# A change to a kernel

A Trainium2 kernel in raw Bass. Each change is traced through the code before it is run; then its result is given, and at the end why.

## The inputs

From the reference program:

~~~python
kernel_name = 'mk_decoder_preln_d1_seqx_r4_ae3bd0'
~~~

The reference program's inputs, by name, type and shape:

~~~text
x: float32 [8, 256, 256]
ctx_1024: float32 [8, 77, 256]
mask_BxSxS2_bk1: bool [8, 256, 77]
L0_attn_W_q: float32 [256, 256]
L0_attn_W_k: float32 [256, 256]
L0_attn_W_v: float32 [256, 256]
L0_attn_W_o: float32 [256, 256]
L0_xattn_W_Q: float32 [256, 1024]
L0_xattn_W_K: float32 [256, 1024]
L0_xattn_W_V: float32 [256, 1024]
L0_xattn_W_O: float32 [1024, 256]
L0_ffn_W_fc: float32 [1024, 256]
L0_ffn_b_fc: float32 [1024]
L0_ffn_A_fc: float32 [16, 256]
L0_ffn_B_fc: float32 [1024, 16]
L0_ffn_W_proj: float32 [256, 1024]
L0_ffn_b_proj: float32 [256]
L0_ffn_A_proj: float32 [16, 1024]
L0_ffn_B_proj: float32 [256, 16]
~~~

## The kernel

This version passes the check below. Parts that the changes do not touch are left out, as marked.

~~~python
from contextlib import ExitStack
import numpy as np
import concourse.bass as bass
from concourse import mybir
P = 128
F32 = mybir.dt.float32
F32R = mybir.dt.float32r
BF16 = mybir.dt.bfloat16
U8 = mybir.dt.uint8
ALU = mybir.AluOpType
ACT = mybir.ActivationFunctionType
AX_X = mybir.AxisListType.X
# ... lines 13 to 18 left out
def decoder_layer(nc, x, ctxT, mask, wqT, wkT, wvT, woT, wQT, wK, wV, wO, wfcT, bfc, Afc, BfcT,
# ... lines 20 to 23 left out
    H = 16
    DH = D // H
    HH = H // 2
# ... lines 27 to 30 left out
    DX = XD // H
# ... lines 32 to 35 left out
    QUAD = 4 * S2
    ROWS2 = H * S2
# ... lines 38 to 43 left out
    with ExitStack() as ctx:
        def sb(name, shape, dt=F32):
            return ctx.enter_context(nc.sbuf_tensor(name, shape, dt))
        def sem(name):
            return ctx.enter_context(nc.semaphore(name))
        bank = ctx.enter_context(nc.psum_tensor("banks", [P, 8, 512], F32))
        def halves(b, w=W):
            return bank[:, b, :].rearrange("p (a n) -> p a n", n=w)
        ident = sb("ident", [P, P])
        ident_bf = sb("ident_bf", [P, P], BF16)
# ... lines 54 to 80 left out
        rc_a = sb("rc_a", [P, QT, H])
        q_stack = sb("q_stack", [P, HH, T], F32R)
        k_stack = sb("k_stack", [P, HH, T], F32R)
        v_aug = sb("v_aug", [P, QT, H, 32])
# ... lines 85 to 139 left out
        trig_ld, const_ld, const_ok = sem("trig_ld"), sem("const_ld"), sem("const_ok")
# ... lines 141 to 160 left out
        s_ps, s_max = sem("s_ps"), sem("s_max")
# ... lines 162 to 222 left out
        def ck_low(b, k, g):
            at = slice(g % 2 * QUAD, (g % 2 + 1) * QUAD)
            if last_element(b):
                return (rot_f[k][:, 0:2 * QUAD] if g > 1 else stacks_f[k][:, ROWS2:ROWS2 + 2 * QUAD])[:, at]
# ... lines 227 to 238 left out
        def _(sp):
# ... lines 240 to 282 left out
            def stacks(n, half):
# ... lines 284 to 292 left out
                for w, (stack, pieces, one) in enumerate(((q_stack, 0, 2 * DH), (k_stack, DH, 0))):
                    rows = rot_dram[w].rearrange("c j (i g p) t -> p (c j i) g t", g=HH, p=2)
                    for p in range(2):
                        at = 64 * p + pieces
                        sp.dma_start(stack[at:at + 2 * DH, part, :].bitcast(F32),
                                     rows[p, :, part]).then_inc(stack_ld[half], 16)
                        at = 64 * p + one
                        sp.dma_start(stack[at:at + DH, part, :].bitcast(F32),
# ... lines 301 to 306 left out
            def shifts(a):
                sp.wait_ge(mT_ok, a + 1)
                sp.sem_inc(waited_sp, 1)
                for p in range(2):
                    sp.dma_start(q_stack[64 * p + SQ:64 * p + SX, :, :].bitcast(F32),
                                 mnegT[p * H:(p + 1) * H, :].bitcast(F32)).then_inc(shift_ld, 16)
# ... lines 313 to 414 left out
        def _(pool):
            pool.memset(ident[:], 0.0)
            pool.memset(causal_qk[:], 0.0).then_inc(const_ok, 1)
            pool.wait_ge(const_ok, 1)
            pool.affine_select(out=ident[:], in_=ident[:], compare_op=ALU.not_equal, fill=1.0, base=0,
                               pattern=[[-1, P]], channel_multiplier=1).then_inc(const_ok, 1)
            pool.affine_select(out=causal_qk[:, 1, :], in_=causal_qk[:, 1, :], compare_op=ALU.is_ge, fill=NEG, base=0,
                               pattern=[[-1, P]], channel_multiplier=1).then_inc(const_ok, 1)
            pool.wait_ge(const_ok, 2)
            pool.tensor_copy(ident_bf[:], ident[:]).then_inc(const_ok, 1)
            pool.memset(x2[:, 1, :], 0.0).then_inc(rows_zero, 1)
            pool.memset(half_a[:], -0.5)
            pool.memset(v_aug[:], 0.0).then_inc(const_ok, 1)
            pool.wait_ge(const_ok, 5)
            pool.memset(v_aug[:, :, :, DH:DH + 1], 1.0).then_inc(const_ok, 1)
            pool.memset(k_stack[:].bitcast(F32), 1.0).then_inc(const_ok, 1)
# ... lines 431 to 610 left out
        def _(pe):
# ... lines 612 to 617 left out
            def keys(m):
# ... lines 619 to 623 left out
                at = 3 + 2 * ((5 * m - 2) % 2) if m else 3
                for half in range(2):
                    for k in range(KD):
                        mm = product(bank[:, at + half, 0:HS], both(wk2, slice(None), k, slice(m * P, m * P + P)),
# ... lines 628 to 630 left out
            def fold(m, k):
# ... lines 632 to 636 left out
                for half in range(2):
                    if k == 0:
                        if m > 0:
                            pe.wait_ge(fold_ok[1], 2 * m - 1 + half)
                        at = 3 + 2 * ((5 * m + 1 + half) % 2)
                    else:
                        if half == 0:
                            pe.wait_ge(fold_ok[0], 2 * m + 2)
                        elif m + 1 < XM:
                            pe.wait_ge(kx_hi, m + 2)
                            pe.wait_ge(kx_lo, m + 2)
                        at = 3 + 2 * ((5 * m + 4 + half) % 2)
                    for first_, last_, i, j in ((True, False, 0, 0), (False, False, 0, 1), (False, True, 1, 0)):
                        for p in range(2):
                            rows = slice(64 * p, 64 * p + DX)
                            mm = pe.matmul(bank[:, at + p, 0:HS], wq2[i][rows, m, k * P:(k + 1) * P],
                                           kT[m % 2][j][rows, half * HS:(half + 1) * HS], start=first_, stop=last_,
                                           skip_group_check=True)
                    mm.then_inc(fold_ps, 1)
            def values2(t):
                if t == 0:
                    pe.wait_ge(w_lo[WV_W], 1)
                    for k in range(KD):
                        pe.wait_ge(fold_ok[k], 2 * XM)
                rows = min(P, NS - t * P)
                for half in range(2):
                    n = 2 * t + half
                    if n >= 4:
                        pe.wait_ge(vx_ok, n - 3)
                    for k in range(KD):
                        mm = product(bank[0:rows, 3 + n % 4, :], both(ctx_s, slice(None), k, slice(t * P, t * P + rows)),
                                     both(wfc, slice(None), k, slice(half * 512, (half + 1) * 512)),
                                     k == 0, k == KD - 1)
                    mm.then_inc(vx_ps, 1)
            def gather_largest(n):
                pe.wait_ge(wmax_ok[n], 1)
                if n == 0:
                    pe.wait_ge(lora_add, 4)
                pe.transpose(bank[0:32, 7, 0:P], wmax[:, n, 0:1].broadcast_to([P, 32]), ident[:]).then_inc(wmax_ps[n], 1)
            def spread_largest(n):
                pe.wait_ge(wmax_ok[n], 2)
                pe.transpose(bank[:, 7, 0:32], wmax[0:32, n, 1:2].broadcast_to([32, P]), ident[0:32, 0:32]).then_inc(wmax_ps[n], 1)
            def lora_down(c):
                if c == 0:
                    pe.wait_ge(wstep[1], 1)
                    pe.wait_ge(lora_ld, 16 * 2)
                    pe.wait_ge(lora_rows_ld, 16 * 5)
                else:
                    pe.wait_ge(lora_add, c)
                for j in range(2):
                    m = 2 * c + j
                    mm = pe.matmul(bank[:, 7, j * D:(j + 1) * D], lora_a[:, m * P:(m + 1) * P], x2[:, 1, :],
                                   start=True, stop=True)
                mm.then_inc(down_ps, 1)
            def transpose_a(a):
                if a == 0:
                    pe.wait_ge(const_ok, 7)
                pe.wait_ge(xn_a_ok, a + 1)
                if a == 1:
                    pe.wait_ge(trig, 2)
                if not (a < 2):
                    pe.wait_ge(att_ok, a - 1)
                for k in range(KD):
                    for q in range(QT):
                        mm = pe.transpose(bank[:, 1, k * T + q * P:k * T + (q + 1) * P],
                                          xn_a[:, q, k * P:(k + 1) * P], ident[:])
                mm.then_inc(xaT_ps, 1)
            def project(a, w):
                if w == 0:
                    pe.wait_ge(xaT_hi, a + 1)
                    pe.wait_ge(xaT_lo, a + 1)
                    if a == 0:
                        pe.wait_ge(w_lo[QKV_W], 1)
                    else:
                        pe.wait_ge(v_ok, a)
                for j in range(2):
                    for k in range(KD):
                        mm = product(halves(2 - w)[:, j, :],
                                     both(wqkv, slice(None), k, slice(w * D + j * P, w * D + (j + 1) * P)),
                                     both(xaT, slice(None), k), k == 0, k == KD - 1)
                mm.then_inc(qk_ps, 1)
            def project_v(a):
                pe.wait_ge(trig, 2 * a + 1)
                for q in range(QT):
                    for k in range(KD):
# ... lines 722 to 727 stand in the diff
                    pe.wait_ge(trig, 2 * rotated)
                    if a > 0:
                        pe.wait_ge(x1_ok, a)
                elif g == 1:
                    pe.wait_ge(v_ok, a + 1)
                    pe.wait_ge(s_max, H * a + 1)
                else:
                    if g == HH // 2:
                        pe.wait_ge(stack_ld[1], 16 * STACK_DMAS * (a + 1))
                    pe.wait_ge(s_max, H * a + 2 * g - 1)
                banks = ((2 * g) % 3, (2 * g + 1) % 3)
                for q in (1, 0):
                    for p in range(2):
                        rows = slice(64 * p, 64 * p + SQ)
                        keys_q = (q + 1) * P
                        mm = pe.matmul(halves(banks[p])[:, 1 - q, 0:keys_q], q_stack[rows, g, q * P:(q + 1) * P],
# ... lines 744 to 749 stand in the diff
                                      mneg_s[:, 1 - q].rearrange("p a c h -> p (a c h)").bitcast(F32), ident[:])
                mm.then_inc(mT_ps, 1)
            def shifted(a, g):
                if g == 0:
                    pe.wait_ge(shift_ld, 16 * 2 * (a + 1))
                ring, bk = shifted_banks(a, g)
                if g >= ring:
                    pe.wait_ge(p_ok, HH * a + g + 1 - ring)
                for k in (1, 0):
                    for p in range(2):
                        rows = slice(64 * p, 64 * p + SX)
                        mm = pe.matmul(halves(bk + p)[:, 1 - k, k * P:T], k_stack[rows, g, k * P:(k + 1) * P],
                                       q_stack[rows, g, k * P:T], start=(k == 1), stop=(k == 0), skip_group_check=True)
                mm.then_inc(st_ps, 1)
            def weigh(a, g):
                pe.wait_ge(causal_ok, HH * a + 2 * g + 2)
                if g == 0:
                    pe.wait_ge(v_ok, a + 1)
                if g == 2:
                    pe.wait_ge(u_ok, 2 * a + 1)
                dst = halves(2)[:, g % 2, :]
                for j in range(4):
                    pe.matmul(dst[32 * j:32 * j + 32, :], v_aug[:, 0, 4 * g + j, :],
                              probs[:, (4 * g + j) % 8, P:3 * P], start=True, stop=False, skip_group_check=True)
                for j in range(4):
                    mm = pe.matmul(dst[32 * j:32 * j + 32, P:T], v_aug[:, 1, 4 * g + j, :],
                                   probs[:, (4 * g + j) % 8, 0:P], start=False, stop=True, skip_group_check=True)
                mm.then_inc(pv_ps, 1)
            def turn_a(a):
                pe.wait_ge(u_ok, 2 * a + 2)
                for q in range(QT):
                    for g in range(4):
                        mm = pe.transpose(bank[:, q, g * P:(g + 1) * P], unnorm[:, g, q * P:(q + 1) * P], ident[:])
                mm.then_inc(ut_ps, 1)
            def turn_back_a(a):
                pe.wait_ge(att_ok, a + 1)
                for k in range(KD):
                    for q in range(QT):
                        mm = pe.transpose(bank[:, 0, k * T + q * P:k * T + (q + 1) * P],
                                          attn[:, q, k * P:(k + 1) * P], ident[:])
                mm.then_inc(atT_ps, 1)
            def output_a(a):
                pe.wait_ge(att_hi, a + 1)
                pe.wait_ge(att_lo, a + 1)
                if a == 0:
                    pe.wait_ge(w_lo[WO_W], 1)
                for q in range(QT):
                    for k in range(KD):
                        mm = product(halves(0)[:, q, :], both(attn_s, slice(None), k, slice(q * P, (q + 1) * P)),
                                     both(wo, slice(None), k), k == 0, k == KD - 1)
                mm.then_inc(o_ps, 1)
            def transpose_b(b, n):
                pe.wait_ge(xn_b_ok, norm_index(b, n) + 1)
                if n == 0 and b == 0:
                    pe.wait_ge(vx_ok, 2 * VT)
                elif n == 0 and not last_element(b):
                    pe.wait_ge(gl_ok, 4 * b - 3)
                elif n == 1 and last_element(b):
                    pe.wait_ge(y_ok, b)
                for k in range(KD):
                    for q in range(QT):
                        mm = pe.transpose(bank[:, turned_bank(b, n), k * T + q * P:k * T + (q + 1) * P],
                                          xn_b[:, q, k * P:(k + 1) * P], ident[:])
                mm.then_inc(xbT_ps, 1)
            def scores2(b, g):
                pe.wait_ge(ck_hi, 4 * b + g + 1)
                pe.wait_ge(ck_lo, 4 * b + g + 1)
                if g == 0:
                    pe.wait_ge(xbT_hi, norm_index(b, 0) + 1)
                    pe.wait_ge(xbT_lo, norm_index(b, 0) + 1)
                    pe.wait_ge(mask_ok, b + 1)
                    if not last_element(b):
                        pe.wait_ge(gl_ok, 4 * b)
                else:
                    pe.wait_ge(sub_ok, 4 * b + g)
                at = scores2_bank(b)
                for q in range(QT):
                    pe.matmul(bank[:, at + q, 0:QUAD], ident_bf[:], mask_bf[:, q].rearrange("p a s -> p (a s)"),
                              start=True, stop=False)
                for q in range(QT):
                    for k in range(KD):
                        mm = product(bank[:, at + q, 0:QUAD], both(normed(b), slice(None), k, slice(q * P, (q + 1) * P)),
                                     (ck_high(b, k, g), ck_low(b, k, g)), False, k == KD - 1)
                mm.then_inc(s2_ps, 1)
            def transpose2(b, g):
# ... lines 835 to 837 left out
                for c in range(2):
                    for p in range(2):
                        for q in range(QT):
                            at = (q * 4 + 2 * c + p) * S2
                            width = min(P, 8 * S2 - at)
                            mm = pe.transpose(bank[0:width, 5 + c, p * T + q * P:p * T + (q + 1) * P],
                                              sc2[g % 2].rearrange("p q a s -> p (q a s)")[:, at:at + width], ident[:])
                mm.then_inc(t2_ps, 1)
            def weigh2(b, g):
# ... lines 847 to 849 left out
                for c in range(2):
                    for j in range(4):
                        col = (2 * g + c) * P + 32 * j
                        mm = pe.matmul(halves(5)[32 * j:32 * j + 32, c, :], v2w[:, col:col + 32],
                                       cross_weights(b)[:, 2 * c + j // 2, :], start=True, stop=True, skip_group_check=True)
                mm.then_inc(c2_ps, 1)
            def output2(b, g):
# ... lines 857 to 864 left out
                for c in range(2):
                    m = 2 * g + c
                    for q in range(QT):
                        mm = product(halves(output2_bank(b))[:, q, :], both(c2, slice(None), c, slice(q * P, (q + 1) * P)),
                                     both(wo2, slice(None), m), m == 0 and q == 0, m == XM - 1,
                                     skip_group_check=True)
                mm.then_inc(o2_ps, 1)
            def narrow(b):
# ... lines 873 to 876 left out
                for k in range(KD):
                    for piece in range(2):
                        mm = pe.matmul(bank[:, 7, 0:T], up_a[:, k, :], normed(b)[piece][:, k, :],
                                       start=(k == 0 and piece == 0), stop=(k == KD - 1 and piece == 1))
                mm.then_inc(up_ps, 1)
            def hidden(b, g):
# ... lines 883 to 890 left out
                for c in range(2):
                    m = 2 * g + c
                    for k in range(KD):
                        for piece in range(2):
                            pe.matmul(halves(hidden_bank(b, g))[:, c, :], wfc[0][:, k, m * P:(m + 1) * P], normed(b)[piece][:, k, :],
                                      start=(c == 0 and k == 0 and piece == 0), stop=False, skip_group_check=True)
# ... lines 897 to 900 left out
                for c in range(2):
                    m = 2 * g + c
                    mm = pe.matmul(halves(hidden_bank(b, g))[:, c, :], up_b[:, m * P:(m + 1) * P], up_x[:], start=False, stop=True,
                                   skip_group_check=True)
                mm.then_inc(fc_ps, 1)
            def project_down(b, g):
# ... lines 907 to 909 left out
                for c in range(2):
                    m = 2 * g + c
                    for q in range(QT):
                        mm = product(halves(7)[:, q, :], both(hid, slice(None), m, slice(q * P, (q + 1) * P)),
                                     both(wpj, slice(None), m), m == 0 and q == 0, m == FM - 1,
                                     skip_group_check=True)
# ... lines 916 to 1207 left out
        def _(act):
# ... lines 1209 to 1215 left out
            def keys(m):
# ... lines 1217 to 1219 left out
                at = 3 + 2 * ((5 * m - 2) % 2) if m else 3
                copy(kT[m % 2][0].rearrange("p (h n) -> p h n", h=2), bank[:, at:at + 2, 0:HS], kx_hi)
            def fold(m, half):
# ... lines 1223 to 1226 left out
                at = 3 + 2 * ((5 * m + 1 + half) % 2)
                copy(folded(i, half), bank[:, at:at + 2, 0:HS].rearrange("p a (b s) -> p b a s", s=S2), fold_ok[0])
            def values2(t):
# ... lines 1230 to 1232 left out
                for half in range(2):
                    n = 2 * t + half
                    act.wait_ge(vx_ps, n + 1)
                    act.activation(v_stage[t][0:rows, half * 512:(half + 1) * 512], bank[0:rows, 3 + n % 4, :],
# ... lines 1237 to 1239 left out
            def xaT_part(a):
                act.wait_ge(xaT_ps, a + 1)
                act.wait_ge(v_ps, a)
                copy(xaT[0][:].rearrange("p k t -> p (k t)"), bank[:, 1, :], xaT_hi)
            def values(a):
                act.wait_ge(v_ps, a + 1)
                act.wait_ge(pv_ps, 4 * a)
                copy(v_aug[:, :, :, 0:DH], halves(2).rearrange("p q (h d) -> p q h d", h=H), v_ok)
# ... lines 1248 to 1252 left out
            def maxima(a):
                act.wait_ge(mT_ps, a + 1)
                act.wait_ge(shift_ld, 32 * a)
                copy(mnegT[:], bank[0:32, 0, 0:T], mT_ok)
            def exponentials(a, g, rotated):
# ... lines 1258 to 1266 left out
                act.activation(probs[:, n:n + 2, :], bank[:, bk:bk + 2, P:4 * P], ACT.Exp,
# ... lines 1268 to 1273 left out
            def attention_hi(a):
                act.wait_ge(atT_ps, a + 1)
                copy(attn_s[0].rearrange("p k t -> p (k t)"), bank[:, 0, :], att_hi)
            def xbT_part(b, n):
# ... lines 1278 to 1282 left out
                copy(normed(b)[0][:].rearrange("p k t -> p (k t)"), bank[:, turned_bank(b, n), :], xbT_hi)
# ... lines 1284 to 1294 left out
            def probabilities2(b, g):
# ... lines 1296 to 1302 left out
                copy(cross_weights(b).rearrange("p (c a) t -> p c (a t)", c=2), bank[:, 5:7, :], p2T_ok)
# ... lines 1304 to 1307 left out
            def narrow(b):
                act.wait_ge(up_ps, b + 1)
                act.wait_ge(fc_ps, 4 * b)
                copy(up_x[:], bank[:, 7, 0:T], up_hi)
# ... lines 1312 to 1545 left out
        def _(dve):
# ... lines 1547 to 1554 left out
            def largest_of_all(n):
                dve.wait_ge(wmax_ps[n], 1)
                dve.tensor_reduce(wmax[0:32, n, 1:2], bank[0:32, 7, 0:P], AX_X, ALU.max).then_inc(wmax_ok[n], 1)
            def scale(n, k):
                dve.wait_ge(wmax_ps[n], 2)
                dve.tensor_scalar(wscale[:, n:n + 1], bank[:, 7, 0:1], 1.0 / QMAX, None, ALU.mult).then_inc(wstep[n], 1)
# ... lines 1561 to 1589 left out
            def narrow_lo(b):
                dve.wait_ge(up_hi, b + 1)
                low(up_x[32:64, :], bank[32:64, 7, 0:T], up_x[32:64, :], up_lo)
            def add_lora(n, k, c):
# ... lines 1594 to 1596 left out
                dve.scalar_tensor_tensor(out=w, in0=bank[:, 7, :], scalar=LORA_SCALE, in1=w,
# ... lines 1598 to 1603 left out
            def keys(m):
                dve.wait_ge(kx_hi, m + 1)
                at = 3 + 2 * ((5 * m - 2) % 2) if m else 3
                low(kT[m % 2][1].rearrange("p (h n) -> p h n", h=2), bank[:, at:at + 2, 0:HS],
                    kT[m % 2][0].rearrange("p (h n) -> p h n", h=2), kx_lo)
            def fold(m, half):
# ... lines 1610 to 1613 left out
                at = 3 + 2 * ((5 * m + 4 + half) % 2)
                dve.tensor_copy(folded(i, half), bank[:, at:at + 2, 0:HS].rearrange("p a (b s) -> p b a s", s=S2)) \
# ... lines 1616 to 1645 left out
            def xaT_part(a):
                dve.wait_ge(xaT_hi, a + 1)
                low(xaT[1][:].rearrange("p k t -> p (k t)"), bank[:, 1, :],
# ... lines 1649 to 1664 left out
            def maxima(a, h):
                if h == 0:
                    dve.wait_ge(m_split, 2 * a)
                    if a == 0:
                        dve.wait_ge(const_ok, 3)
# ... lines 1670 to 1672 left out
                for q in (1, 0):
                    keys_q = (q + 1) * P
                    scores_q = bank[:, h % 3, (1 - q) * 2 * P:(1 - q) * 2 * P + keys_q]
# ... lines 1676 to 1679 left out
                last.then_inc(s_max, 1)
            def split_max(a):
                dve.wait_ge(s_max, H * a + H)
# ... lines 1683 to 1686 left out
            def attention(a):
                dve.wait_ge(ut_ps, a + 1)
                u = bank[:, 0:QT, :].rearrange("p q (h e) -> p q h e", h=H)
                dve.reciprocal(rc_a[:], u[:, :, :, DH]).then_inc(rca_ok, 1)
                dve.wait_ge(rca_ok, a + 1)
                for q in range(QT):
                    last = dve.tensor_tensor(attn[:, q, :].rearrange("p (h d) -> p h d", h=H), u[:, q, :, 0:DH],
                                             rc_a[:, q].rearrange("p h -> p h ()").broadcast_to([P, H, DH]), ALU.mult)
                last.then_inc(att_ok, 1)
            def attention_lo(a):
                dve.wait_ge(att_hi, a + 1)
                low(attn_s[1].rearrange("p k t -> p (k t)"), bank[:, 0, :],
# ... lines 1699 to 1718 left out
            def xbT_part(b, n):
                dve.wait_ge(xbT_hi, norm_index(b, n) + 1)
                low(normed(b)[1][:].rearrange("p k t -> p (k t)"), bank[:, turned_bank(b, n), :],
                    normed(b)[0][:].rearrange("p k t -> p (k t)"), xbT_lo)
            def softmax2(b, g):
                r = g % 2
                at = scores2_bank(b)
                dve.wait_ge(s2_ps, 4 * b + g + 1)
                ps = bank[:, at:at + QT, 0:QUAD].rearrange("p q (a s) -> p q a s", s=S2)
# ... lines 1728 to 2044 left out
def kernel(x, ctx_1024, mask_BxSxS2_bk1, L0_attn_W_q, L0_attn_W_k, L0_attn_W_v, L0_attn_W_o, L0_xattn_W_Q,
# ... lines 2046 to 2049 left out
    H = 16
    nb, tokens, d = x.shape
    hw = d // H
    def rotary_order(w):
        w = np.asarray(w).reshape(H // 2, 2, hw // 2, 2, d)
        return w.transpose(4, 3, 2, 0, 1).reshape(d, d)
    cos, sin = rotary_tables(tokens, hw, H)
# ... lines 2057 to 2078 left out
~~~

## The check

Each version is built for the chip and then run in the instruction-level simulator with its race detector on. The run must end, and the outputs must be finite and agree with the reference within bounds. A version can fail by a data race, a semaphore race, a deadlock, NaN or inf, wrong values, a read of memory that it has not written, or a refusal by the build. The simulator fills memory that was never written with NaN and refuses most reads of bytes that still belong to an earlier tile.

## Change 1, to the kernel above

~~~diff
--- before.py
+++ after.py
@@ -722,6 +722,11 @@
                         mm = product(halves(2)[:, q, :], both(xaT, slice(None), k, slice(q * P, (q + 1) * P)),
                                      both(wqkv, slice(None), k, slice(2 * D, 3 * D)), k == 0, k == KD - 1)
                 mm.then_inc(v_ps, 1)
+            def keep_busy(at, n):
+                pe.wait_ge(const_ok, 7)
+                for _ in range(n):
+                    pe.matmul(bank[:, at, 3 * P:4 * P], ident_bf[:], ident_bf[:], start=False, stop=False,
+                              skip_group_check=True)
             def scores(a, g, rotated):
                 if g == 0:
                     pe.wait_ge(stack_ld[0], 16 * STACK_DMAS * (a + 1))
@@ -744,6 +749,7 @@
                                        k_stack[rows, g, 0:keys_q], start=(q == 1), stop=(q == 0), skip_group_check=True)
                 mm.then_inc(s_ps, 1)
             def transpose_max(a):
+                keep_busy((H - 1) % 3, 12)
                 pe.wait_ge(m_split, 2 * a + 2)
                 for q in range(QT):
                     mm = pe.transpose(bank[0:32, 0, q * P:(q + 1) * P],
~~~

### Trace

1. The diff, hunk by hunk.
- Hunk 1 adds `keep_busy(at, n)` on the PE stream: a wait `const_ok >= 7`, then `n` matmuls of `ident_bf` by `ident_bf` into `bank[:, at, 3 * P:4 * P]`, with `start=False, stop=False` and no semaphore increment.
- Hunk 2 calls `keep_busy((H - 1) % 3, 12)` at the top of `transpose_max(a)`, before `pe.wait_ge(m_split, 2 * a + 2)`. With H = 16, `at` = 15 % 3 = 0: bank 0, columns 384 to 511, all 128 partitions.

2. Operand legality. Both inputs are bf16 SBUF [128, 128]. The output is 128 fp32 columns, bytes 1536 to 2047 of one bank. All legal for the PE.

3. Is `const_ok >= 7` reachable, and is `ident_bf` written by then? Pool increments in order: `causal_qk` memset 1, two `affine_select` 2 and 3, `tensor_copy(ident_bf[:], ident[:])` 4, `v_aug` memsets 5 and 6, `k_stack` memset 7. The value 7 needs all seven printed increments, the copy included. `transpose_a(0)` has passed the same wait earlier on the PE, so this adds no deadlock and no ambiguous wait.

4. Who else uses bank 0 at this point? `scores(a, g)` uses `banks = ((2 * g) % 3, (2 * g + 1) % 3)`, HH = 8.
- g = 0: heads 0, 1 in banks 0, 1. g = 1: heads 2, 3 in banks 2, 0.
- g = 4: heads 8, 9 in banks 2, 0.
- g = 6: heads 12, 13 in banks 0, 1. g = 7: heads 14, 15 in banks 2, 0.

Head 15, the last one, lies in bank 0, the bank that `keep_busy` writes.

5. What has the PE waited for by then? `scores(a, 7)` waits `s_max >= H * a + 2 * g - 1` = 16a + 13: heads 0 to 12 are reduced. That frees bank 0 (head 12) and bank 2 (head 11). It says nothing of heads 13, 14, 15, and head 15 cannot be read before `scores(a, 7)` raises `s_ps`.

6. What ordered the old write to bank 0? `transpose_max` writes `bank[0:32, 0, q * P:(q + 1) * P]` after `m_split >= 2a + 2`. `split_max(a)` begins with `dve.wait_ge(s_max, H * a + H)`, so that wait stands behind the reads of head 15; its increments are in left-out lines. The new matmuls are issued before this wait.

7. Do the bytes overlap? DVE `maxima(a, h)` reads `bank[:, h % 3, (1 - q) * 2 * P:(1 - q) * 2 * P + keys_q]`. For h = 15: q = 1 reads columns 0 to 255, q = 0 reads 256 to 383. The filler writes 384 to 511. The bytes are disjoint, so no score is altered by address.

8. Do disjoint columns close the suspicion? The Trainium skill, "PSUM — Partial Sum Buffer", states that two engines on one bank and quadrant at once collide even on disjoint columns, and that guarding goes by bank and quadrant, not by address. Both accesses cover all four quadrants of bank 0. With only `const_ok >= 7`, long satisfied, in front of them, and unless the left-out call order puts another wait there, the 12 matmuls are unordered against the DVE reads of head 15. By its `s_max` waits alone, for a = 0 the PE holds `s_max >= 13`, the read ends at 16; for a = 1 it holds 29 against 32; every a has the same gap of three in these waits.

9. Could another wait lie between `scores(a, 7)` and `transpose_max(a)`? The PE call order is in left-out lines 916 to 1207. Among the printed PE functions the largest `s_max` wait is 16a + 13, and only `transpose_max` waits on `m_split`. No printed `s_max` or `m_split` wait orders the filler after head 15.

10. Are unwritten bytes accumulated on? The same page states that a matmul without the first flag adds where the bit is set and overwrites where it is clear, and that the flag clears the whole bank on the quadrants written. `scores(a, 7)` has `start=(q == 1)` into bank 0 over 128 partitions, and then writes columns 0 to 383 only. Bits on 384 to 511 are clear, so the first filler overwrites and the rest sum to 12 times the identity, which is finite. The page gives matmuls as completing in program order, so PE against PE is ordered, row tiles apart. The head 15 writer is row tile p = 1 (rows from 64) and the filler spans all rows, a lesser concern.

11. Later readers of columns 384 to 511. ACT `maxima` copies `bank[0:32, 0, 0:T]`, the columns written by the transposes (0 to 255 for QT = 2). `turn_a` and `turn_back_a` rewrite bank 0 by transposes before `attention` and `attention_hi` read it. `mT_ps` is raised on a later PE instruction, so it covers the fillers. The filler values reach no printed reader.

12. Weighing. Legality, semaphores and values close in steps 2, 3, 10 and 11. The open fault is step 8: PE writes into bank 0 ahead of the `m_split` wait while DVE still has to read head 15 there. The remaining doubts are the left-out call order and that the columns are disjoint. The forecast is a PSUM bank conflict reported as a data race, first at a = 0.

Verdict before the run: it fails with a data race (chance of passing: 30 in 100).

### Result

The version failed with a data race.

~~~text
PsumBankConflict: PSUM bank conflict (core 0): DVE READ(banks) and the earlier PE WRITE(banks) both use PSUM bank 0, partitions 0-31, and nothing orders them: the earlier instruction is PE instruction #640 and engine DVE is only synchronized with PE instructions through #628.
Prior Instruction I-2031 :  PE Matmult out=[dt.float32@banks_set+384:[[4096, 128], [1, 128]]] in=[dt.bfloat16@ident_bf_set:[[128, 128], [1, 128]], dt.bfloat16@ident_bf_set:[[128, 128], [1, 128]]] start_tensor_calc=False stop_tensor_calc=False tile_size=(128, 128) tile_position=(0, 0) 
Current Instruction I-7273 : DVE TENSOR_TENSOR_REDUCE_ADD_MIN out=[dt.float32@banks_set:[[4096, 128], [1, 256]], dt.float32@mneg_set+15:[[32, 128], [1, 1]]] in=[dt.float32@banks_set:[[4096, 128], [1, 256]], dt.bfloat16@causal_qk_set:[[256, 128], [1, 256]], 1267650600228229400000000000000, -1] isa_opcode=174 verify=True op_name=TENSOR_TENSOR_REDUCE_ADD_MIN rd1_en=True subdim=0 shape=CustomDveShape.TTSS imm2=0.0 row=1 perf_max=0 stateful=False 
~~~

## Trying a fix

Step 8 found it. DVE I-7273 is the first pass over head 15 (`mneg_set+15`); PE I-2031, #640, is the twelfth filler after #628. PE needs `s_max >= H * a + H` before the fillers; banks 1 and 2 still hold heads 13 and 14, so moving `at` alone cures nothing.

~~~diff
--- before.py
+++ after.py
@@ -750,4 +750,5 @@
                 mm.then_inc(s_ps, 1)
             def transpose_max(a):
+                pe.wait_ge(s_max, H * a + H)
                 keep_busy((H - 1) % 3, 12)
                 pe.wait_ge(m_split, 2 * a + 2)
~~~

The wait puts all 12 fillers after DVE's last score read, while leaving them ahead of `m_split`, so they can still run during `split_max`. It adds no cycle: `m_split` already depends on that count, and the next `s_max` increment needs later scores. It also puts the fillers after head 15's writer, the doubt in step 10. What remains is a left-out user of bank 0 ordered only through `m_split`, which is unlikely. Chance of passing: 90 in 100.

The patched version passed the check.

The run confirms that the added wait orders the fillers and shows no further fault in the check; the patched version was not run on a chip. It cures the fault and keeps all 12 fillers, but gives up their overlap with DVE's reads of heads 13 to 15. By the printed lines bank 1, last used by head 13, would need only `H * a + H - 2`. That `m_split` depends on the count rests partly on left-out lines. That moving `at` alone cures nothing is shown for banks 1 and 2 only; whether one of banks 3 to 7 is free at that point rests on left-out lines.

## Why change 1 failed

The rule comes from the Trainium skill, "PSUM — Partial Sum Buffer": two engines on one bank and quadrant need ordering, even on disjoint columns. Before the change, `pe.wait_ge(m_split, 2 * a + 2)` protected the transposes into bank 0; it likely stands behind `s_max >= H * a + H` in `split_max`.

A chip is harmed whenever the accesses overlap in time: that page gives status 1004, mostly wrong reads and mostly dropped VectorE writes (not run).

The trace in hindsight. Steps 5 and 8 decided it and hold for the reported pair. The results settle both doubts of step 12 for the reported pair: disjoint columns do not help, and no left-out wait orders it. Steps 6 and 9 rested on left-out lines. Step 7 treated DVE as a reader only; I-7273 also writes the bank. Step 11 skipped `exponentials`, whose banks are left out; `shifted` is not shown to use bank 0. The message does not name `a`; PE instruction #640, counted over the left-out call order, falls at a = 1, so "first at a = 0" was wrong. The row-tile concern of step 10 was not reported; in the patched version the `s_max` wait puts head 15's matmuls before the fillers.

To carry over. When a matmul is added or moved ahead of a wait, find the last reader or writer on another engine of the target bank in the quadrants that the matmul writes, not only of the target columns. Check that a wait covering that access stands before the matmul and not after it, and that the next user of that bank and those quadrants on another engine waits for the matmul.
